# A change to a kernel

A Trainium2 kernel in Tile for eight cores. Each change is traced through the code before it is run; then its result is given, and at the end why.

## The inputs

From the reference program:

~~~python
kernel_name = 'mk_vit_tower_d1_tok_img768_r4_a7be16'
~~~

The reference program's inputs, by name, type and shape, before any split over the cores:

~~~text
x: bfloat16 [64, 3, 224, 224]
L0_tok_ln1_g: bfloat16 [768]
L0_tok_ln1_b: bfloat16 [768]
L0_tok_W: bfloat16 [768, 192]
L0_tok_b: bfloat16 [192]
L0_tok_ln2_g: bfloat16 [192]
L0_tok_ln2_b: bfloat16 [192]
L0_attn_w_qkv: bfloat16 [576, 192]
L0_attn_b_qkv: bfloat16 [576]
L0_attn_w_proj: bfloat16 [192, 192]
L0_attn_b_proj: bfloat16 [192]
L0_ffn_ln1_g: bfloat16 [192]
L0_ffn_ln1_b: bfloat16 [192]
L0_ffn_in_w: bfloat16 [576, 192]
L0_ffn_in_b: bfloat16 [576]
L0_ffn_out_w: bfloat16 [192, 192]
L0_ffn_out_b: bfloat16 [192]
L0_ffn_mlp_w1: bfloat16 [192, 768]
L0_ffn_mlp_b1: bfloat16 [768]
L0_ffn_mlp_w2: bfloat16 [768, 192]
L0_ffn_mlp_b2: bfloat16 [192]
L0_ffn_ln2_g: bfloat16 [192]
L0_ffn_ln2_b: bfloat16 [192]
L0_ffn_gate_w: bfloat16 [4, 192]
L0_ffn_gate_b: bfloat16 [4]
L0_ffn_exp_w1: bfloat16 [4, 192, 768]
L0_ffn_exp_b1: bfloat16 [4, 768]
L0_ffn_exp_w2: bfloat16 [4, 768, 192]
L0_ffn_exp_b2: bfloat16 [4, 192]
~~~

## The kernel

This version passes the check below.

~~~python
import concourse.bass as bass
from concourse import mybir
from concourse.masks import make_identity
F32 = mybir.dt.float32
BF = mybir.dt.bfloat16
ALU = mybir.AluOpType
ACTF = mybir.ActivationFunctionType
NG = 2
NT = 7
P = 112
D = 192
GC = NT * P
EPS = 1e-5
def input_shard_spec():
    return {"x": (("core_a", "core_b", "hbm"), None, None, None)}
class Kern:
    def __init__(self, tc, ins, outs):
        self.tc, self.nc, self.ins, self.out = tc, tc.nc, ins, outs[0]
    def tile(self, shape, dt, name):
        return self.const.tile(shape, dt, name=name)
    def mm(self, shape, dt, name):
        return self.pmm.tile(shape, dt, name=name, tag="mm")
    def load_x(self, g):
        nc = self.nc
        X = self.xp.tile([56, 3, 16, 224], BF, name=f"X{g}", tag="X")
        for b in range(4):
            src = self.ins["x"][4 * g + b].rearrange("c (h q) w -> h c (q w)", q=16)
            (nc.sync if b % 2 == 0 else nc.scalar).dma_start(out=X[14 * b:14 * b + 14].rearrange("h c q w -> h c (q w)"), in_=src)
        return X
    def row_bcast(self, name, n=P):
        t = self.tile([n, D], BF, name=f"bc_{name}")
        self.nc.gpsimd.dma_start(out=t[:], in_=self.ins[name][None, :].to_broadcast([n, D]))
        return t
    def setup(self):
        nc, ins = self.nc, self.ins
        self.ident = self.tile([128, 128], BF, "ident")
        make_identity(nc, self.ident[:])
        self.ones = self.tile([128, 128], BF, "ones")
        nc.vector.memset(self.ones[:], 1.0)
        self.mhalf = self.tile([P, NT], F32, "mhalf")
        nc.vector.memset(self.mhalf[:], -0.5)
        self.tri = self.tile([P, NT, 4, 4], F32, "tri")
        nc.vector.memset(self.tri[:], 0.0)
        for e in range(1, 4):
            nc.vector.memset(self.tri[:, :, e, 0:e], 1.0)
        wtg = self.hp.tile([128, 2, 6, D], BF, name="wtg", tag="hT")
        wt, wg = wtg[:, 0], wtg[:, 1]
        nc.sync.dma_start(out=wt.rearrange("r (ph c) e -> r ph c e", ph=2),
                          in_=ins["L0_tok_W"][:, :].rearrange("(ph r c) e -> r ph c e", ph=2, c=3))
        g1 = self.tile([128, 6], BF, "g1")
        b1 = self.tile([128, 6], BF, "b1")
        for t, n in ((g1, "L0_tok_ln1_g"), (b1, "L0_tok_ln1_b")):
            nc.gpsimd.dma_start(out=t[:].rearrange("r (ph c) -> r ph c", ph=2),
                                in_=ins[n][:].rearrange("(ph r c) -> r ph c", ph=2, c=3))
        nc.vector.tensor_tensor(out=wg, in0=wt, in1=g1[:].unsqueeze(2).to_broadcast([128, 6, D]), op=ALU.mult)
        b1bc = self.tmp.tile([128, 6, P], BF, name="b1bc")
        nc.vector.tensor_copy(out=b1bc[:], in_=b1[:].unsqueeze(2).to_broadcast([128, 6, P]))
        ps = self.mm([128, 2, D], F32, "ps_c")
        for i in range(6):
            nc.tensor.matmul(ps[:, 0, :], lhsT=self.ones[:], rhs=wg[:, i, :], start=i == 0, stop=i == 5)
        for i in range(6):
            nc.tensor.matmul(ps[:P, 1, :], lhsT=b1bc[:, i, :], rhs=wt[:, i, :], start=i == 0, stop=i == 5)
        cs = self.tmp.tile([128, D], F32, name="cs")
        nc.scalar.mul(cs[:], ps[:, 0, :], 1.0 / 768)
        self.wc = self.tile([128, 6, D + 1], BF, "wc")
        nc.vector.tensor_tensor(out=self.wc[:, :, 0:D], in0=wg, in1=cs[:].unsqueeze(1).to_broadcast([128, 6, D]), op=ALU.subtract)
        nc.vector.memset(self.wc[:, :, D:D + 1], 1.0)
        tb = self.row_bcast("L0_tok_b")
        self.cbc = self.tile([P, D], F32, "cbc")
        nc.vector.tensor_tensor(out=self.cbc[:], in0=ps[:P, 1, :], in1=tb[:], op=ALU.add)
        self.g2 = self.row_bcast("L0_tok_ln2_g")
        self.b2 = self.row_bcast("L0_tok_ln2_b")
    def setup_attn(self, l):
        nc, ins = self.nc, self.ins
        wq, bq, wp, bp = (("L0_attn_w_qkv", "L0_attn_b_qkv", "L0_attn_w_proj", "L0_attn_b_proj") if l == 1 else
                          ("L0_ffn_in_w", "L0_ffn_in_b", "L0_ffn_out_w", "L0_ffn_out_b"))
        nat = self.tmp.tile([96, 6, D], BF, name=f"nat{l}", tag="nat")
        nc.sync.dma_start(out=nat[:], in_=ins[wq][:, :].rearrange("(a r) k -> r a k", r=96))
        natp = self.tmp.tile([96, 2, D], BF, name=f"natp{l}", tag="natp")
        nc.sync.dma_start(out=natp[:], in_=ins[wp][:, :].rearrange("(a r) k -> r a k", r=96))
        wqk = self.tile([97, 2, 2, 12, 32], BF, f"wqk{l}")
        wv = self.tile([97, 2, 12, 16], BF, f"wv{l}")
        nc.gpsimd.memset(wqk[:], 0.0)
        order = "k (d h) -> k h d" if l == 1 else "k (h d) -> k h d"
        for kk in range(2):
            ps = self.mm([96, 576], BF, "ps_w")
            for a in range(6):
                nc.tensor.transpose(ps[:, a * 96:(a + 1) * 96], nat[:, a, kk * 96:(kk + 1) * 96], self.ident[:96, :96])
            for s in range(3):
                src = ps[:, s * D:(s + 1) * D].rearrange(order, h=12)
                dst = wv[:96, kk] if s == 2 else wqk[:96, kk, s, :, 0:16]
                nc.vector.tensor_copy(out=dst, in_=src)
        bt = self.tmp.tile([97, 576], BF, name=f"bt{l}", tag="bt")
        nc.gpsimd.dma_start(out=bt[96:97, :], in_=ins[bq][None, :])
        for s in range(3):
            src = bt[96:97, s * D:(s + 1) * D].rearrange(order, h=12)
            dst = wv[96:97, 1] if s == 2 else wqk[96:97, 1, s, :, 0:16]
            nc.vector.tensor_copy(out=dst, in_=src)
        nc.vector.memset(wqk[96:97, 1, 1, :, 16:17], 1.0)
        wpt = self.tile([97, 2, D], BF, f"wpt{l}")
        ps = self.mm([96, 2, D], BF, "ps_wp")
        for kk in range(2):
            for o in range(2):
                nc.tensor.transpose(ps[:, kk, o * 96:(o + 1) * 96], natp[:, o, kk * 96:(kk + 1) * 96], self.ident[:96, :96])
        nc.vector.tensor_copy(out=wpt[:96], in_=ps[:])
        nc.gpsimd.dma_start(out=wpt[96:97, 1, :], in_=ins[bp][None, :])
        return wqk, wv, wpt
    def setup_ffn(self):
        nc, ins = self.nc, self.ins
        w1 = self.tile([97, 2, 5, 768], BF, "w1")
        w2 = self.tile([128, 5, 6, D], BF, "w2")
        for kk in range(2):
            nc.sync.dma_start(out=w1[:96, kk, 4, :], in_=ins["L0_ffn_mlp_w1"][kk * 96:(kk + 1) * 96, :])
            nc.sync.dma_start(out=w1[:96, kk, 0:4, :], in_=ins["L0_ffn_exp_w1"][:, kk * 96:(kk + 1) * 96, :].rearrange("e k h -> k e h"))
        nc.gpsimd.dma_start(out=w1[96:97, 1, 4, :], in_=ins["L0_ffn_mlp_b1"][None, :])
        nc.gpsimd.dma_start(out=w1[96:97, 1, 0:4, :], in_=ins["L0_ffn_exp_b1"][:, :][None, :, :])
        nc.sync.dma_start(out=w2[:, 4], in_=ins["L0_ffn_mlp_w2"][:, :].rearrange("(m r) e -> r m e", r=128))
        for e in range(4):
            nc.sync.dma_start(out=w2[:, e], in_=ins["L0_ffn_exp_w2"][e].rearrange("(m r) e -> r m e", r=128))
        self.w1, self.w2 = w1, w2
        gn = self.tile([4, D], BF, "gn")
        nc.gpsimd.dma_start(out=gn[:], in_=ins["L0_ffn_gate_w"][:, :])
        self.gw = self.tile([97, 2, 4], BF, "gw")
        ps = self.mm([96, 2, 4], BF, "ps_g")
        for kk in range(2):
            nc.tensor.transpose(ps[:, kk, :], gn[:, kk * 96:(kk + 1) * 96], self.ident[:4, :4])
        nc.vector.tensor_copy(out=self.gw[:96], in_=ps[:])
        nc.gpsimd.dma_start(out=self.gw[96:97, 1, :], in_=ins["L0_ffn_gate_b"][None, :])
        self.eb2 = self.tile([4, D], BF, "eb2")
        nc.gpsimd.dma_start(out=self.eb2[:], in_=ins["L0_ffn_exp_b2"][:, :])
        self.mb2 = self.row_bcast("L0_ffn_mlp_b2")
        self.aff = {}
        for k in (1, 2):
            g = self.tile([96, 2, 2], BF, f"aff{k}")
            nc.gpsimd.dma_start(out=g[:, 0, :], in_=ins[f"L0_ffn_ln{k}_g"][:].rearrange("(a r) -> r a", r=96))
            nc.gpsimd.dma_start(out=g[:, 1, :], in_=ins[f"L0_ffn_ln{k}_b"][:].rearrange("(a r) -> r a", r=96))
            gf = self.tile([96, 2, 2], F32, f"afff{k}")
            nc.vector.tensor_copy(out=gf[:], in_=g[:])
            self.aff[k] = gf
    def rsqrt(self, out, var, eps):
        nc = self.nc
        nc.gpsimd.tensor_scalar(out=out, in0=var, scalar1=eps, scalar2=None, op0=ALU.add)
        nc.gpsimd.tensor_tensor(out=out, in0=out, in1=self.mhalf[:], op=ALU.pow)
    def stats(self, src, name):
        nc = self.nc
        st = self.work.tile([P, NT, 6], F32, name=f"st_{name}", tag="st")
        mv = self.work.tile([P, NT, 2], F32, name=f"mv_{name}", tag="mv")
        for t in range(NT):
            nc.vector.bn_stats(out=st[:, t, :], in_=src[:, t, :])
            nc.vector.bn_aggr(out=mv[:, t, :], in_=st[:, t, :])
        return mv
    def apply(self, dst, src, mean, rstd):
        for t in range(NT):
            self.nc.vector.tensor_scalar(out=dst[:, t, :], in0=src[:, t, :], scalar1=mean[:, t:t + 1] if not isinstance(mean, bass.AP) else mean[:, t:t + 1],
                                         scalar2=rstd[:, t:t + 1], op0=ALU.subtract, op1=ALU.mult)
    def flip(self, src, name, aff=None, img=False):
        nc = self.nc
        xT = self.xt.tile([97, 2, GC], BF, name=f"xT_{name}", tag="xT")
        nc.gpsimd.memset(xT[96:97, 1, :], 1.0)
        for kk in range(2):
            ps = self.mm([96, GC], BF, f"psT_{name}")
            for t in range(NT):
                nc.tensor.transpose(ps[:, t * P:(t + 1) * P], src[:, t, kk * 96:(kk + 1) * 96], self.ident[:P, :P])
            dst, sp = xT[:96, kk, :], ps[:]
            if img:
                dst = dst.rearrange("k (b u h) -> k u b h", b=4, h=14)
                sp = sp.rearrange("k (u b h) -> k u b h", b=4, h=14)
            if aff is None:
                nc.vector.tensor_copy(out=dst, in_=sp)
            else:
                nc.vector.tensor_scalar(out=dst, in0=sp, scalar1=aff[:, 0, kk:kk + 1], scalar2=aff[:, 1, kk:kk + 1],
                                        op0=ALU.mult, op1=ALU.add)
        return xT
    def tok(self, g):
        nc = self.nc
        X = self.load_x(g)
        yr = self.big.tile([P, NT, D + 2], F32, name=f"yr{g}", tag="b1")
        for t in range(NT):
            ps = self.mm([128, 6, P], BF, "psX")
            for wh in range(2):
                w = 7 * wh + t
                xs = self.work.tile([56, 768], BF, name="xs", tag="xs", bufs=4)
                nc.vector.tensor_copy(out=xs[:].rearrange("p (a w) -> p a w", w=16), in_=X[:, :, :, w * 16:(w + 1) * 16].rearrange("p c q w -> p (c q) w"))
                for ph in range(2):
                    for c in range(3):
                        nc.tensor.transpose(ps[:, ph * 3 + c, 56 * wh:56 * wh + 56], xs[:, c * 256 + ph * 128:c * 256 + (ph + 1) * 128], self.ident[:56, :56])
            xk = self.work.tile([128, 6, P], BF, name="xk", tag="xk")
            nc.vector.tensor_copy(out=xk[:], in_=ps[:])
            sq = self.work.tile([128, 6, P], BF, name="sq", tag="sq")
            nc.scalar.activation(out=sq[:], in_=ps[:], func=ACTF.Square)
            py = self.mm([P, D + 2], F32, "py")
            for i in range(6):
                nc.tensor.matmul(py[:, 0:D + 1], lhsT=xk[:, i, :], rhs=self.wc[:, i, :], start=i == 0, stop=i == 5)
            for i in range(6):
                nc.tensor.matmul(py[:, D + 1:D + 2], lhsT=sq[:, i, :], rhs=self.ones[:, 0:1], start=i == 0, stop=i == 5)
            nc.scalar.copy(yr[:, t, :], py[:])
        m = self.work.tile([P, NT], F32, name=f"m{g}", tag="m")
        rs = self.work.tile([P, NT], F32, name=f"rs{g}", tag="rs")
        nc.vector.tensor_scalar(out=m[:], in0=yr[:, :, D], scalar1=1.0 / 768, scalar2=None, op0=ALU.mult)
        nc.vector.tensor_tensor(out=m[:], in0=m[:], in1=m[:], op=ALU.mult)
        nc.vector.scalar_tensor_tensor(out=rs[:], in0=yr[:, :, D + 1], scalar=1.0 / 768, in1=m[:], op0=ALU.mult, op1=ALU.subtract)
        self.rsqrt(rs[:], rs[:], EPS)
        y = yr[:, :, 0:D]
        for t in range(NT):
            nc.vector.scalar_tensor_tensor(out=y[:, t, :], in0=yr[:, t, 0:D], scalar=rs[:, t:t + 1], in1=self.cbc[:], op0=ALU.mult, op1=ALU.add)
        mv = self.stats(y, f"y{g}")
        rs2 = self.work.tile([P, NT], F32, name=f"rs2{g}", tag="rs")
        self.rsqrt(rs2[:], mv[:, :, 1], EPS)
        z = y
        self.apply(z, y, mv[:, :, 0], rs2)
        h0 = self.tile([P, NT, D], BF, f"h0_{g}")
        nc.gpsimd.tensor_tensor(out=z, in0=z, in1=self.g2[:].unsqueeze(1).to_broadcast([P, NT, D]), op=ALU.mult)
        nc.gpsimd.tensor_tensor(out=h0[:], in0=z, in1=self.b2[:].unsqueeze(1).to_broadcast([P, NT, D]), op=ALU.add)
        return h0
    def attn(self, l, g, xT, W):
        nc = self.nc
        wqk, wv, wpt = W
        qk = [self.qkp.tile([128, 3, 4, 196], BF, name=f"qk{l}{g}{s}", tag=f"qk{s}") for s in range(2)]
        for s in range(2):
            for j in range(3):
                for ip in range(2):
                    ps = self.mm([128, 392], F32, "psqk")
                    for kk in range(2):
                        nc.tensor.matmul(ps[:], lhsT=wqk[:96 + kk, kk, s].rearrange("k h d -> k (h d)")[:, j * 128:(j + 1) * 128],
                                         rhs=xT[:96 + kk, kk, ip * 392:(ip + 1) * 392], start=kk == 0, stop=kk == 1)
                    nc.vector.tensor_copy(out=qk[s][:, j, 2 * ip:2 * ip + 2, :].rearrange("p b c -> p (b c)"), in_=ps[:])
        v = self.qkp.tile([P, 4, 2, 12, 17], BF, name=f"v{l}{g}", tag="v")
        nc.gpsimd.memset(v[:, :, :, :, 16:17], 1.0)
        for b in range(4):
            ps = self.mm([P, 2, D], F32, "psv")
            for ch in range(2):
                for kk in range(2):
                    lhs = xT[:96 + kk, kk, b * 196 + 84 * ch:b * 196 + 84 * ch + P]
                    nc.tensor.matmul(ps[:, ch, :], lhsT=lhs, rhs=wv[:96 + kk, kk].rearrange("k h d -> k (h d)"), start=kk == 0, stop=kk == 1)
            nc.vector.tensor_copy(out=v[:, b, :, :, 0:16], in_=ps[:].rearrange("p c (h d) -> p c h d", d=16))
        aT = self.qkp.tile([97, 2, NT * 2, 56], BF, name=f"aT{l}{g}", tag="aT")
        nc.gpsimd.memset(aT[96:97, 1], 1.0)
        q, k = qk
        for b in range(4):
            po = self.ppo.tile([128, 2, 12, 17], F32, name="po", tag="po")
            for j in range(3):
                for hp in range(2):
                    S = self.psS.tile([P, 2, 512], F32, name="S", tag="S")
                    for i in range(2):
                        r = 32 * (2 * hp + i)
                        for ch in range(2):
                            nc.tensor.matmul(S[:, i, ch * 196:(ch + 1) * 196], lhsT=k[r:r + 32, j, b, 84 * ch:84 * ch + 112],
                                             rhs=q[r:r + 32, j, b, :], start=True, stop=True, tile_position=(r, 0))
                    pt = self.pp.tile([P, 2, 392], BF, name="pt", tag="pt")
                    nc.scalar.activation(out=pt[:], in_=S[:, :, 0:392], func=ACTF.Exp, scale=0.25)
                    for i in range(2):
                        h = 4 * j + 2 * hp + i
                        for qc in range(2):
                            for ch in range(2):
                                kn = 84 if ch == 0 else P
                                c0 = ch * 196 + 68 * qc
                                nc.tensor.matmul(po[:, qc, h, :], lhsT=pt[:kn, i, c0:c0 + 128], rhs=v[:kn, b, ch, h, :],
                                                 start=ch == 0, stop=ch == 1, skip_group_check=True)
            rec = self.work.tile([128, 2, 12, 1], F32, name="rec", tag="rec")
            nc.vector.reciprocal(out=rec[:], in_=po[:, :, :, 16:17])
            at = self.work.tile([128, 2, 12, 16], BF, name="at", tag="at")
            nc.vector.tensor_tensor(out=at[:], in0=po[:, :, :, 0:16], in1=rec[:].to_broadcast([128, 2, 12, 16]), op=ALU.mult)
            pt = self.mm([96, 2, 2, 128], BF, "pat")
            for kk in range(2):
                for qc in range(2):
                    nc.tensor.transpose(pt[:, kk, qc, :], at[:, qc].rearrange("p h d -> p (h d)")[:, kk * 96:(kk + 1) * 96], self.ident[:])
            for qc, (u0, u1, c0) in enumerate(((0, 9, 0), (9, 14, 58))):
                nc.vector.tensor_copy(out=aT[:96, :, u0:u1, b * 14:(b + 1) * 14],
                                      in_=pt[:, :, qc, c0:c0 + 14 * (u1 - u0)].rearrange("k a (u h) -> k a u h", h=14))
        def proj(ps, t):
            for kk in range(2):
                nc.tensor.matmul(ps, lhsT=aT[:96 + kk, kk, 2 * t:2 * t + 2, :].rearrange("k u p -> k (u p)"), rhs=wpt[:96 + kk, kk, :], start=kk == 0, stop=kk == 1)
        return proj
    def add_proj(self, proj, res, out):
        for t0 in range(0, NT, 2):
            n = min(2, NT - t0)
            ps = self.mm([P, 2, D], F32, "psp")
            for i in range(n):
                proj(ps[:, i, :], t0 + i)
            self.nc.vector.tensor_tensor(out=out[:, t0:t0 + n, :], in0=ps[:, 0:n, :], in1=res[:, t0:t0 + n, :], op=ALU.add)
    def expert(self, e, xT, t0, n):
        nc = self.nc
        hT = self.hp.tile([128, 6, 4 * P], BF, name="hT", tag="hT")
        N = n * P
        for mp in range(3):
            S = self.psS.tile([128, 2, 512], F32, name="S", tag="S")
            for i in range(2):
                m = 2 * mp + i
                for kk in range(2):
                    nc.tensor.matmul(S[:, i, 0:N], lhsT=self.w1[:96 + kk, kk, e, m * 128:(m + 1) * 128],
                                     rhs=xT[:96 + kk, kk, t0 * P:t0 * P + N], start=kk == 0, stop=kk == 1)
            nc.scalar.activation(out=hT[:, 2 * mp:2 * mp + 2, 0:N], in_=S[:, :, 0:N], func=ACTF.Gelu)
        return hT
    def w2mm(self, e, hT, ps, i):
        for m in range(6):
            self.nc.tensor.matmul(ps, lhsT=hT[:, m, i * P:(i + 1) * P], rhs=self.w2[:, e, m, :], start=m == 0, stop=m == 5)
    def ffn(self, g, h1, x1):
        nc = self.nc
        chunks = ((0, 4), (4, 3))
        xT = self.flip(x1, f"m{g}")
        x1b = self.big.tile([P, NT, D], F32, name=f"x1b{g}", tag="b1")
        nc.gpsimd.tensor_tensor(out=x1b[:], in0=x1[:], in1=self.mb2[:].unsqueeze(1).to_broadcast([P, NT, D]), op=ALU.add)
        x2 = x1b
        for t0, n in chunks:
            hT = self.expert(4, xT, t0, n)
            for i in range(n):
                ps = self.mm([P, D], F32, "psm")
                self.w2mm(4, hT, ps[:], i)
                nc.vector.tensor_tensor(out=x2[:, t0 + i, :], in0=ps[:], in1=x1b[:, t0 + i, :], op=ALU.add)
        mv = self.stats(x2, f"x2{g}")
        rs = self.work.tile([P, NT], F32, name=f"rsm{g}", tag="rs")
        self.rsqrt(rs[:], mv[:, :, 1], EPS)
        xm = self.work.tile([P, NT, D], BF, name=f"xm{g}", tag="xn")
        self.apply(xm, x2, mv[:, :, 0], rs)
        xT = self.flip(xm, f"e{g}", self.aff[2])
        base = self.big.tile([P, NT, D], F32, name=f"base{g}", tag="base")
        nc.gpsimd.tensor_tensor(out=base[:], in0=x2[:], in1=h1[:], op=ALU.add)
        pg = self.mm([P, NT, 4], F32, "pg")
        for t in range(NT):
            for kk in range(2):
                nc.tensor.matmul(pg[:, t, :], lhsT=xT[:96 + kk, kk, t * P:(t + 1) * P], rhs=self.gw[:96 + kk, kk, :], start=kk == 0, stop=kk == 1)
        W = lambda n, s: self.work.tile(s, F32, name=f"{n}{g}", tag=n)
        lg = W("lg", [P, NT, 4])
        nc.vector.tensor_copy(out=lg[:], in_=pg[:])
        sh = [P, NT, 4, 4]
        le, lo = lg[:].unsqueeze(3).to_broadcast(sh), lg[:].unsqueeze(2).to_broadcast(sh)
        c1, c2 = W("c1", sh), W("c2", sh)
        nc.vector.tensor_tensor(out=c1[:], in0=lo, in1=le, op=ALU.is_gt)
        nc.vector.tensor_tensor(out=c2[:], in0=lo, in1=le, op=ALU.is_equal)
        nc.vector.tensor_tensor(out=c2[:], in0=c2[:], in1=self.tri[:], op=ALU.mult)
        nc.vector.tensor_tensor(out=c1[:], in0=c1[:], in1=c2[:], op=ALU.add)
        sel, tmp, ss = W("sel", [P, NT, 4]), W("tmp", [P, NT, 4]), W("ss", [P, NT, 1])
        nc.vector.reduce_sum(out=sel[:].unsqueeze(3), in_=c1[:], axis=mybir.AxisListType.X)
        nc.vector.tensor_scalar(out=sel[:], in0=sel[:], scalar1=1.5, scalar2=None, op0=ALU.is_lt)
        nc.vector.tensor_tensor(out=tmp[:], in0=sel[:], in1=lg[:], op=ALU.mult)
        nc.vector.reduce_sum(out=ss[:], in_=tmp[:], axis=mybir.AxisListType.X)
        nc.vector.scalar_tensor_tensor(out=tmp[:], in0=ss[:].to_broadcast([P, NT, 4]), scalar=-0.5, in1=lg[:], op0=ALU.mult, op1=ALU.add)
        nc.scalar.activation(out=tmp[:], in_=tmp[:], func=ACTF.Tanh)
        nc.vector.tensor_scalar(out=tmp[:], in0=tmp[:], scalar1=0.5, scalar2=0.5, op0=ALU.mult, op1=ALU.add)
        gt = W("gt", [P, NT, 4])
        nc.vector.tensor_tensor(out=gt[:], in0=tmp[:], in1=sel[:], op=ALU.mult)
        gb = self.work.tile([P, NT, 4], BF, name=f"gb{g}", tag="gb")
        nc.vector.tensor_copy(out=gb[:], in_=gt[:])
        pgt = self.mm([4, GC], BF, "pgt")
        for t in range(NT):
            nc.tensor.transpose(pgt[:, t * P:(t + 1) * P], gb[:, t, :], self.ident[:P, :P])
        gT = self.work.tile([4, GC], BF, name=f"gT{g}", tag="gT")
        nc.vector.tensor_copy(out=gT[:], in_=pgt[:])
        for t0 in range(0, NT, 2):
            n = min(2, NT - t0)
            ps = self.mm([P, 2, D], F32, "psb")
            for i in range(n):
                nc.tensor.matmul(ps[:, i, :], lhsT=gT[:, (t0 + i) * P:(t0 + i + 1) * P], rhs=self.eb2[:], start=True, stop=True)
            nc.vector.tensor_tensor(out=base[:, t0:t0 + n, :], in0=ps[:, 0:n, :], in1=base[:, t0:t0 + n, :], op=ALU.add)
        res = self.tile([P, NT, D], BF, f"res{g}")
        for t0, n in chunks:
            for e in range(4):
                hT = self.expert(e, xT, t0, n)
                for i in range(n):
                    ps = self.mm([P, D], F32, "pse")
                    self.w2mm(e, hT, ps[:], i)
                    t = t0 + i
                    nc.vector.scalar_tensor_tensor(out=(res if e == 3 else base)[:, t, :], in0=ps[:], scalar=gt[:, t, e:e + 1],
                                                   in1=base[:, t, :], op0=ALU.mult, op1=ALU.add)
        return res
    def share(self, g, res):
        nc, tc = self.nc, self.tc
        every = self.xp.tile([P, 8, NT * D], BF, name=f"every{g}", tag="X")
        with tc.collective(replica_groups=[list(range(8))], shared_outs=[every[:]], sems=1) as cc:
            (recv,) = cc.sems
            inc = cc.remote_dma_broadcast_einops(every[:], res[:].rearrange("p t e -> p (t e)"), remote_sem=recv, repeat="R p f -> S p R f")
            cc.wait_inc(recv, 16, acquire=[every[:]])
        for r in range(8):
            for wh in range(2):
                out = self.out[8 * r + 4 * g:8 * r + 4 * g + 4].rearrange("b (h w t) e -> w (b h) (t e)", w=2, t=NT)[wh]
                (nc.sync if wh == 0 else nc.scalar).dma_start(out=out, in_=every[56 * wh:56 * wh + 56, r])
    def run(self):
        nc, tc = self.nc, self.tc
        with (tc.sbuf_pool(name="const", bufs=1) as self.const, tc.sbuf_pool(name="xp", bufs=2) as self.xp,
              tc.sbuf_pool(name="work", bufs=2) as self.work, tc.sbuf_pool(name="tmp", bufs=1) as self.tmp, tc.sbuf_pool(name="big", bufs=1) as self.big, tc.sbuf_pool(name="xt", bufs=2) as self.xt,
              tc.sbuf_pool(name="qkp", bufs=2) as self.qkp, tc.sbuf_pool(name="pp", bufs=4) as self.pp,
              tc.sbuf_pool(name="hp", bufs=2) as self.hp,
              tc.psum_pool(name="psS", bufs=2) as self.psS, tc.psum_pool(name="pmm", bufs=3) as self.pmm,
              tc.psum_pool(name="ppo", bufs=1) as self.ppo):
            self.setup()
            h0 = [self.tok(0)]
            W1 = self.setup_attn(1)
            h0.append(self.tok(1))
            W2 = self.setup_attn(2)
            self.setup_ffn()
            st = [dict(h0=h0[g]) for g in range(NG)]
            for stage in (self.layer1, self.layer2):
                for g in range(NG):
                    stage(g, st[g], W1 if stage == self.layer1 else W2)
            for g in range(NG):
                self.share(g, self.ffn(g, st[g]["h1"], st[g]["x1"]))
    def layer1(self, g, s, W):
        nc = self.nc
        mv = self.stats(s["h0"], f"h0{g}")
        rs = self.work.tile([P, NT], F32, name=f"rsa{g}", tag="rs")
        self.rsqrt(rs[:], mv[:, :, 1], EPS)
        xn = self.work.tile([P, NT, D], BF, name=f"xa{g}", tag="xn")
        self.apply(xn, s["h0"], mv[:, :, 0], rs)
        proj = self.attn(1, g, self.flip(xn, f"a{g}", img=True), W)
        s["h1"] = self.tile([P, NT, D], BF, f"h1_{g}")
        self.add_proj(proj, s["h0"], s["h1"])
    def layer2(self, g, s, W):
        nc = self.nc
        h1 = s["h1"]
        mv = self.stats(h1, f"h1{g}")
        rs = self.work.tile([P, NT], F32, name=f"rsb{g}", tag="rs")
        self.rsqrt(rs[:], mv[:, :, 1], EPS)
        x = self.work.tile([P, NT, D], BF, name=f"x{g}", tag="x")
        self.apply(x, h1, mv[:, :, 0], rs)
        r2 = self.work.tile([P, NT], F32, name=f"r2{g}", tag="r2")
        nc.vector.tensor_tensor(out=r2[:], in0=rs[:], in1=rs[:], op=ALU.mult)
        nc.vector.tensor_tensor(out=r2[:], in0=r2[:], in1=mv[:, :, 1], op=ALU.mult)
        self.rsqrt(r2[:], r2[:], EPS)
        nc.vector.tensor_tensor(out=r2[:], in0=r2[:], in1=rs[:], op=ALU.mult)
        xn = self.work.tile([P, NT, D], BF, name=f"xb{g}", tag="xn")
        self.apply(xn, h1, mv[:, :, 0], r2)
        proj = self.attn(2, g, self.flip(xn, f"b{g}", self.aff[1], img=True), W)
        s["x1"] = self.work.tile([P, NT, D], BF, name=f"x1{g}", tag="x1")
        self.add_proj(proj, x, s["x1"])
def kernel(tc, ins, outs):
    Kern(tc, ins, outs).run()
~~~

## The check

Each version is built for the chip and then run in the instruction-level simulator with its race detector on. The run must end, and the outputs must be finite and agree with the reference within bounds. A version can fail by a data race, a semaphore race, a deadlock, NaN or inf, wrong values, a read of memory that it has not written, or a refusal by the build. The simulator fills memory that was never written with NaN and refuses most reads of bytes that still belong to an earlier tile. Tile gives a tile its slot at its first write; tiles of one tag take their slots in the order in which the code first writes them, while other ready work may be reordered; a deadlock over slots is found when the kernel is built. The race detector takes semaphore waits and drains, with what follows from them, as order. Queue order serves between TensorE's matmuls and transposes, except in the row-tile case below; on another engine it does not order a compute instruction's write after an earlier compute instruction's read, whatever the distance. It also counts as data races, when nothing orders them, two engines on one PSUM bank and 32-partition quadrant, reads included; two matmuls from different row tiles of one tiling mode into one bank and quadrant; and two Pool instructions in which different Q7 cores both read or both write the same 16 partitions, the cores being counted from each operand's start partition. A wait on an engine's compute instruction covers its earlier compute instructions. Most reads of SBUF or PSUM bytes last written under another tensor's name are refused, padding included.

## Change 1, to the kernel above

~~~diff
--- before.py
+++ after.py
@@ -11,6 +11,7 @@
 D = 192
 GC = NT * P
 EPS = 1e-5
+CHUNKS = ((0, 4), (4, 3))
 def input_shard_spec():
     return {"x": (("core_a", "core_b", "hbm"), None, None, None)}
 class Kern:
@@ -20,12 +21,15 @@
         return self.const.tile(shape, dt, name=name)
     def mm(self, shape, dt, name):
         return self.pmm.tile(shape, dt, name=name, tag="mm")
-    def load_x(self, g):
-        nc = self.nc
-        X = self.xp.tile([56, 3, 16, 224], BF, name=f"X{g}", tag="X")
-        for b in range(4):
-            src = self.ins["x"][4 * g + b].rearrange("c (h q) w -> h c (q w)", q=16)
-            (nc.sync if b % 2 == 0 else nc.scalar).dma_start(out=X[14 * b:14 * b + 14].rearrange("h c q w -> h c (q w)"), in_=src)
+    def load_x(self):
+        X = self.xp.tile([120, 3, 16, 224], BF, name="X", tag="X")
+        for g in range(NG):
+            for b in range(4):
+                src = self.ins["x"][4 * g + b].rearrange("c (h q) w -> h c (q w)", q=16)
+                lo = 64 * g + 14 * b
+                self.nc.sync.dma_start(out=X[lo:lo + 14].rearrange("h c q w -> h c (q w)"), in_=src)
+        self.nc.scalar.dma_start(out=X[56:64].rearrange("h c q w -> h c (q w)"),
+                                 in_=self.ins["x"][0].rearrange("c (h q) w -> h c (q w)", q=16)[0:8])
         return X
     def row_bcast(self, name, n=P):
         t = self.tile([n, D], BF, name=f"bc_{name}")
@@ -45,7 +49,7 @@
             nc.vector.memset(self.tri[:, :, e, 0:e], 1.0)
         wtg = self.hp.tile([128, 2, 6, D], BF, name="wtg", tag="hT")
         wt, wg = wtg[:, 0], wtg[:, 1]
-        nc.sync.dma_start(out=wt.rearrange("r (ph c) e -> r ph c e", ph=2),
+        nc.scalar.dma_start(out=wt.rearrange("r (ph c) e -> r ph c e", ph=2),
                           in_=ins["L0_tok_W"][:, :].rearrange("(ph r c) e -> r ph c e", ph=2, c=3))
         g1 = self.tile([128, 6], BF, "g1")
         b1 = self.tile([128, 6], BF, "b1")
@@ -75,12 +79,11 @@
         wq, bq, wp, bp = (("L0_attn_w_qkv", "L0_attn_b_qkv", "L0_attn_w_proj", "L0_attn_b_proj") if l == 1 else
                           ("L0_ffn_in_w", "L0_ffn_in_b", "L0_ffn_out_w", "L0_ffn_out_b"))
         nat = self.tmp.tile([96, 6, D], BF, name=f"nat{l}", tag="nat")
-        nc.sync.dma_start(out=nat[:], in_=ins[wq][:, :].rearrange("(a r) k -> r a k", r=96))
+        nc.scalar.dma_start(out=nat[:], in_=ins[wq][:, :].rearrange("(a r) k -> r a k", r=96))
         natp = self.tmp.tile([96, 2, D], BF, name=f"natp{l}", tag="natp")
-        nc.sync.dma_start(out=natp[:], in_=ins[wp][:, :].rearrange("(a r) k -> r a k", r=96))
-        wqk = self.tile([97, 2, 2, 12, 32], BF, f"wqk{l}")
+        nc.scalar.dma_start(out=natp[:], in_=ins[wp][:, :].rearrange("(a r) k -> r a k", r=96))
+        wqk = self.tile([97, 2, 2, 12, 16], BF, f"wqk{l}")
         wv = self.tile([97, 2, 12, 16], BF, f"wv{l}")
-        nc.gpsimd.memset(wqk[:], 0.0)
         order = "k (d h) -> k h d" if l == 1 else "k (h d) -> k h d"
         for kk in range(2):
             ps = self.mm([96, 576], BF, "ps_w")
@@ -88,15 +91,14 @@
                 nc.tensor.transpose(ps[:, a * 96:(a + 1) * 96], nat[:, a, kk * 96:(kk + 1) * 96], self.ident[:96, :96])
             for s in range(3):
                 src = ps[:, s * D:(s + 1) * D].rearrange(order, h=12)
-                dst = wv[:96, kk] if s == 2 else wqk[:96, kk, s, :, 0:16]
+                dst = wv[:96, kk] if s == 2 else wqk[:96, kk, s]
                 nc.vector.tensor_copy(out=dst, in_=src)
         bt = self.tmp.tile([97, 576], BF, name=f"bt{l}", tag="bt")
         nc.gpsimd.dma_start(out=bt[96:97, :], in_=ins[bq][None, :])
         for s in range(3):
             src = bt[96:97, s * D:(s + 1) * D].rearrange(order, h=12)
-            dst = wv[96:97, 1] if s == 2 else wqk[96:97, 1, s, :, 0:16]
+            dst = wv[96:97, 1] if s == 2 else wqk[96:97, 1, s]
             nc.vector.tensor_copy(out=dst, in_=src)
-        nc.vector.memset(wqk[96:97, 1, 1, :, 16:17], 1.0)
         wpt = self.tile([97, 2, D], BF, f"wpt{l}")
         ps = self.mm([96, 2, D], BF, "ps_wp")
         for kk in range(2):
@@ -140,90 +142,112 @@
     def rsqrt(self, out, var, eps):
         nc = self.nc
         nc.gpsimd.tensor_scalar(out=out, in0=var, scalar1=eps, scalar2=None, op0=ALU.add)
-        nc.gpsimd.tensor_tensor(out=out, in0=out, in1=self.mhalf[:], op=ALU.pow)
-    def stats(self, src, name):
-        nc = self.nc
-        st = self.work.tile([P, NT, 6], F32, name=f"st_{name}", tag="st")
-        mv = self.work.tile([P, NT, 2], F32, name=f"mv_{name}", tag="mv")
-        for t in range(NT):
-            nc.vector.bn_stats(out=st[:, t, :], in_=src[:, t, :])
-            nc.vector.bn_aggr(out=mv[:, t, :], in_=st[:, t, :])
-        return mv
-    def apply(self, dst, src, mean, rstd):
-        for t in range(NT):
-            self.nc.vector.tensor_scalar(out=dst[:, t, :], in0=src[:, t, :], scalar1=mean[:, t:t + 1] if not isinstance(mean, bass.AP) else mean[:, t:t + 1],
-                                         scalar2=rstd[:, t:t + 1], op0=ALU.subtract, op1=ALU.mult)
-    def flip(self, src, name, aff=None, img=False):
-        nc = self.nc
+        nc.gpsimd.tensor_tensor(out=out, in0=out, in1=self.mhalf[:, 0:out.shape[-1]], op=ALU.pow)
+    def stats(self, src, t0, n, want_var=False):
+        nc = self.nc
+        st = self.work.tile([P, 4, 6], F32, name="st", tag="st")
+        mv = self.work.tile([P, 4, 2], F32, name="mv", tag="mv", bufs=4)
+        for i in range(n):
+            nc.vector.bn_stats(out=st[:, i, :], in_=src[:, t0 + i, :])
+            nc.vector.bn_aggr(out=mv[:, i, :], in_=st[:, i, :])
+        rs = self.work.tile([P, 4], F32, name="rstd", tag="rstd", bufs=4)
+        self.rsqrt(rs[:, 0:n], mv[:, 0:n, 1], EPS)
+        return (mv[:, :, 0], rs) if not want_var else (mv[:, :, 0], rs, mv[:, :, 1])
+    def apply(self, dst, d0, src, t0, n, mean, rstd):
+        for i in range(n):
+            self.nc.vector.tensor_scalar(out=dst[:, d0 + i, :], in0=src[:, t0 + i, :], scalar1=mean[:, i:i + 1],
+                                         scalar2=rstd[:, i:i + 1], op0=ALU.subtract, op1=ALU.mult)
+    def new_xT(self, name):
         xT = self.xt.tile([97, 2, GC], BF, name=f"xT_{name}", tag="xT")
-        nc.gpsimd.memset(xT[96:97, 1, :], 1.0)
+        self.nc.gpsimd.memset(xT[96:97, 1, :], 1.0)
+        return xT
+    def flip(self, xT, src, s0, t0, n, aff=None, img=False):
+        nc = self.nc
         for kk in range(2):
-            ps = self.mm([96, GC], BF, f"psT_{name}")
-            for t in range(NT):
-                nc.tensor.transpose(ps[:, t * P:(t + 1) * P], src[:, t, kk * 96:(kk + 1) * 96], self.ident[:P, :P])
-            dst, sp = xT[:96, kk, :], ps[:]
+            ps = self.mm([96, 4 * P], BF, "psT")
+            for i in range(n):
+                nc.tensor.transpose(ps[:, i * P:(i + 1) * P], src[:, s0 + i, kk * 96:(kk + 1) * 96], self.ident[:P, :P])
+            dst, sp = xT[:96, kk, t0 * P:(t0 + n) * P], ps[:, 0:n * P]
             if img:
-                dst = dst.rearrange("k (b u h) -> k u b h", b=4, h=14)
+                dst = xT[:96, kk, :].rearrange("k (b u h) -> k u b h", b=4, h=14)[:, 2 * t0:2 * (t0 + n)]
                 sp = sp.rearrange("k (u b h) -> k u b h", b=4, h=14)
             if aff is None:
                 nc.vector.tensor_copy(out=dst, in_=sp)
             else:
                 nc.vector.tensor_scalar(out=dst, in0=sp, scalar1=aff[:, 0, kk:kk + 1], scalar2=aff[:, 1, kk:kk + 1],
                                         op0=ALU.mult, op1=ALU.add)
-        return xT
-    def tok(self, g):
-        nc = self.nc
-        X = self.load_x(g)
-        yr = self.big.tile([P, NT, D + 2], F32, name=f"yr{g}", tag="b1")
-        for t in range(NT):
-            ps = self.mm([128, 6, P], BF, "psX")
-            for wh in range(2):
-                w = 7 * wh + t
-                xs = self.work.tile([56, 768], BF, name="xs", tag="xs", bufs=4)
-                nc.vector.tensor_copy(out=xs[:].rearrange("p (a w) -> p a w", w=16), in_=X[:, :, :, w * 16:(w + 1) * 16].rearrange("p c q w -> p (c q) w"))
-                for ph in range(2):
-                    for c in range(3):
-                        nc.tensor.transpose(ps[:, ph * 3 + c, 56 * wh:56 * wh + 56], xs[:, c * 256 + ph * 128:c * 256 + (ph + 1) * 128], self.ident[:56, :56])
-            xk = self.work.tile([128, 6, P], BF, name="xk", tag="xk")
-            nc.vector.tensor_copy(out=xk[:], in_=ps[:])
-            sq = self.work.tile([128, 6, P], BF, name="sq", tag="sq")
-            nc.scalar.activation(out=sq[:], in_=ps[:], func=ACTF.Square)
-            py = self.mm([P, D + 2], F32, "py")
-            for i in range(6):
-                nc.tensor.matmul(py[:, 0:D + 1], lhsT=xk[:, i, :], rhs=self.wc[:, i, :], start=i == 0, stop=i == 5)
-            for i in range(6):
-                nc.tensor.matmul(py[:, D + 1:D + 2], lhsT=sq[:, i, :], rhs=self.ones[:, 0:1], start=i == 0, stop=i == 5)
-            nc.scalar.copy(yr[:, t, :], py[:])
-        m = self.work.tile([P, NT], F32, name=f"m{g}", tag="m")
-        rs = self.work.tile([P, NT], F32, name=f"rs{g}", tag="rs")
-        nc.vector.tensor_scalar(out=m[:], in0=yr[:, :, D], scalar1=1.0 / 768, scalar2=None, op0=ALU.mult)
-        nc.vector.tensor_tensor(out=m[:], in0=m[:], in1=m[:], op=ALU.mult)
-        nc.vector.scalar_tensor_tensor(out=rs[:], in0=yr[:, :, D + 1], scalar=1.0 / 768, in1=m[:], op0=ALU.mult, op1=ALU.subtract)
-        self.rsqrt(rs[:], rs[:], EPS)
-        y = yr[:, :, 0:D]
-        for t in range(NT):
-            nc.vector.scalar_tensor_tensor(out=y[:, t, :], in0=yr[:, t, 0:D], scalar=rs[:, t:t + 1], in1=self.cbc[:], op0=ALU.mult, op1=ALU.add)
-        mv = self.stats(y, f"y{g}")
-        rs2 = self.work.tile([P, NT], F32, name=f"rs2{g}", tag="rs")
-        self.rsqrt(rs2[:], mv[:, :, 1], EPS)
-        z = y
-        self.apply(z, y, mv[:, :, 0], rs2)
-        h0 = self.tile([P, NT, D], BF, f"h0_{g}")
-        nc.gpsimd.tensor_tensor(out=z, in0=z, in1=self.g2[:].unsqueeze(1).to_broadcast([P, NT, D]), op=ALU.mult)
-        nc.gpsimd.tensor_tensor(out=h0[:], in0=z, in1=self.b2[:].unsqueeze(1).to_broadcast([P, NT, D]), op=ALU.add)
+    def tok(self, X):
+        nc = self.nc
+        E = self.tile([120, 288], F32, "E")
+        nc.gpsimd.memset(E[:], 0.0)
+        nc.vector.tensor_copy(out=E[:, P:P + 120], in_=self.ident[:120, :120])
+        ssq = self.tile([120, 2 * NT], F32, "ssq")
+        yr = [self.big.tile([P, NT, D + 1], F32, name=f"yr{g}", tag="b1") for g in range(NG)]
+        h0 = [self.tile([P, NT, D], BF, f"h0_{g}") for g in range(NG)]
+        for t0, n in CHUNKS:
+            for t in range(t0, t0 + n):
+                xk = self.work.tile([128, NG, 6, P], BF, name="xk", tag="xk")
+                for wh in range(2):
+                    w = NT * wh + t
+                    pix = X[:, :, :, w * 16:(w + 1) * 16].rearrange("p c q w -> p (c q) w")
+                    xs = self.work.tile([120, 768], BF, name="xs", tag="xs", bufs=3)
+                    nc.vector.tensor_copy(out=xs[:].rearrange("p (a w) -> p a w", w=16), in_=pix)
+                    sq = self.work.tile([120, 768], BF, name="sq", tag="sq", bufs=1)
+                    nc.scalar.activation(out=sq[:], in_=xs[:], func=ACTF.Square, accum_out=ssq[:, w:w + 1])
+                    ps = self.mm([128, 6, 120], BF, "psX")
+                    for ph in range(2):
+                        for c in range(3):
+                            nc.tensor.transpose(ps[:, ph * 3 + c, :], xs[:, c * 256 + ph * 128:c * 256 + (ph + 1) * 128], self.ident[:120, :120])
+                    for g in range(NG):
+                        eng = nc.vector.tensor_copy if g == 0 else nc.scalar.copy
+                        eng(xk[:, g, :, 56 * wh:56 * wh + 56], ps[:, :, 64 * g:64 * g + 56])
+                py = self.psS.tile([P, NG, 512], F32, name="py", tag="S")
+                for g in range(NG):
+                    for i in range(6):
+                        nc.tensor.matmul(py[:, g, 0:D + 1], lhsT=xk[:, g, i, :], rhs=self.wc[:, i, :], start=i == 0, stop=i == 5)
+                    nc.vector.tensor_copy(out=yr[g][:, t, :], in_=py[:, g, 0:D + 1])
+            for g in range(NG):
+                pq = self.mm([P, NT], F32, "pq")
+                lo = 64 * g
+                for wh in range(2):
+                    c0 = P + lo - 56 * wh
+                    nc.tensor.matmul(pq[:, 0:n], lhsT=E[lo:lo + 56, c0:c0 + P], rhs=ssq[lo:lo + 56, NT * wh + t0:NT * wh + t0 + n],
+                                     start=wh == 0, stop=wh == 1)
+                m = self.work.tile([P, NT], F32, name="m", tag="m")
+                rs = self.work.tile([P, NT], F32, name="rs", tag="rs")
+                sl = slice(t0, t0 + n)
+                nc.vector.tensor_scalar(out=m[:, 0:n], in0=yr[g][:, sl, D], scalar1=1.0 / 768, scalar2=None, op0=ALU.mult)
+                nc.vector.tensor_tensor(out=m[:, 0:n], in0=m[:, 0:n], in1=m[:, 0:n], op=ALU.mult)
+                nc.vector.scalar_tensor_tensor(out=rs[:, 0:n], in0=pq[:, 0:n], scalar=1.0 / 768, in1=m[:, 0:n], op0=ALU.mult, op1=ALU.subtract)
+                self.rsqrt(rs[:, 0:n], rs[:, 0:n], EPS)
+                y = yr[g][:, :, 0:D]
+                for t in range(t0, t0 + n):
+                    nc.vector.scalar_tensor_tensor(out=y[:, t, :], in0=y[:, t, :], scalar=rs[:, t - t0:t - t0 + 1], in1=self.cbc[:], op0=ALU.mult, op1=ALU.add)
+                z = self.work.tile([P, 4, D], BF, name="z", tag="z")
+                mean, rs2 = self.stats(y, t0, n)
+                self.apply(z, 0, y, t0, n, mean, rs2)
+                bc = lambda v: v[:].unsqueeze(1).to_broadcast([P, n, D])
+                nc.vector.tensor_tensor(out=z[:, 0:n, :], in0=z[:, 0:n, :], in1=bc(self.g2), op=ALU.mult)
+                nc.vector.tensor_tensor(out=h0[g][:, sl, :], in0=z[:, 0:n, :], in1=bc(self.b2), op=ALU.add)
         return h0
     def attn(self, l, g, xT, W):
         nc = self.nc
         wqk, wv, wpt = W
-        qk = [self.qkp.tile([128, 3, 4, 196], BF, name=f"qk{l}{g}{s}", tag=f"qk{s}") for s in range(2)]
-        for s in range(2):
-            for j in range(3):
+        q = self.qkp.tile([96, 2, GC], BF, name=f"q{l}{g}", tag="q")
+        k = self.qkp.tile([97, 2, GC], BF, name=f"k{l}{g}", tag="k")
+        nc.gpsimd.memset(k[96:97], 1.0)
+        for s, dst in ((0, q), (1, k)):
+            for m in range(2):
                 for ip in range(2):
-                    ps = self.mm([128, 392], F32, "psqk")
+                    ps = self.mm([96, 392], F32, "psqk")
                     for kk in range(2):
-                        nc.tensor.matmul(ps[:], lhsT=wqk[:96 + kk, kk, s].rearrange("k h d -> k (h d)")[:, j * 128:(j + 1) * 128],
+                        nc.tensor.matmul(ps[:], lhsT=wqk[:96 + kk, kk, s].rearrange("k h d -> k (h d)")[:, m * 96:(m + 1) * 96],
                                          rhs=xT[:96 + kk, kk, ip * 392:(ip + 1) * 392], start=kk == 0, stop=kk == 1)
-                    nc.vector.tensor_copy(out=qk[s][:, j, 2 * ip:2 * ip + 2, :].rearrange("p b c -> p (b c)"), in_=ps[:])
+                    nc.vector.tensor_copy(out=dst[:96, m, ip * 392:(ip + 1) * 392], in_=ps[:])
+            if s == 0:
+                qm = self.qm[g]
+                for i in range(6):
+                    nc.sync.dma_start(out=qm[16 * i:16 * i + 16, :, i, :], in_=q[16 * i:16 * i + 16])
         v = self.qkp.tile([P, 4, 2, 12, 17], BF, name=f"v{l}{g}", tag="v")
         nc.gpsimd.memset(v[:, :, :, :, 16:17], 1.0)
         for b in range(4):
@@ -235,26 +259,23 @@
             nc.vector.tensor_copy(out=v[:, b, :, :, 0:16], in_=ps[:].rearrange("p c (h d) -> p c h d", d=16))
         aT = self.qkp.tile([97, 2, NT * 2, 56], BF, name=f"aT{l}{g}", tag="aT")
         nc.gpsimd.memset(aT[96:97, 1], 1.0)
-        q, k = qk
         for b in range(4):
             po = self.ppo.tile([128, 2, 12, 17], F32, name="po", tag="po")
-            for j in range(3):
-                for hp in range(2):
+            for m in range(2):
+                for pr in range(3):
                     S = self.psS.tile([P, 2, 512], F32, name="S", tag="S")
-                    for i in range(2):
-                        r = 32 * (2 * hp + i)
-                        for ch in range(2):
-                            nc.tensor.matmul(S[:, i, ch * 196:(ch + 1) * 196], lhsT=k[r:r + 32, j, b, 84 * ch:84 * ch + 112],
-                                             rhs=q[r:r + 32, j, b, :], start=True, stop=True, tile_position=(r, 0))
+                    for ch in range(2):
+                        nc.tensor.matmul(S[:, ch, 0:392], lhsT=k[:, m, b * 196 + 84 * ch:b * 196 + 84 * ch + P],
+                                         rhs=qm[:, m, 2 * pr:2 * pr + 2, b * 196:(b + 1) * 196], start=True, stop=True)
                     pt = self.pp.tile([P, 2, 392], BF, name="pt", tag="pt")
                     nc.scalar.activation(out=pt[:], in_=S[:, :, 0:392], func=ACTF.Exp, scale=0.25)
                     for i in range(2):
-                        h = 4 * j + 2 * hp + i
+                        h = 6 * m + 2 * pr + i
                         for qc in range(2):
                             for ch in range(2):
                                 kn = 84 if ch == 0 else P
-                                c0 = ch * 196 + 68 * qc
-                                nc.tensor.matmul(po[:, qc, h, :], lhsT=pt[:kn, i, c0:c0 + 128], rhs=v[:kn, b, ch, h, :],
+                                c0 = i * 196 + 68 * qc
+                                nc.tensor.matmul(po[:, qc, h, :], lhsT=pt[:kn, ch, c0:c0 + 128], rhs=v[:kn, b, ch, h, :],
                                                  start=ch == 0, stop=ch == 1, skip_group_check=True)
             rec = self.work.tile([128, 2, 12, 1], F32, name="rec", tag="rec")
             nc.vector.reciprocal(out=rec[:], in_=po[:, :, :, 16:17])
@@ -296,24 +317,25 @@
             self.nc.tensor.matmul(ps, lhsT=hT[:, m, i * P:(i + 1) * P], rhs=self.w2[:, e, m, :], start=m == 0, stop=m == 5)
     def ffn(self, g, h1, x1):
         nc = self.nc
-        chunks = ((0, 4), (4, 3))
-        xT = self.flip(x1, f"m{g}")
+        xT = self.new_xT(f"m{g}")
+        for t0, n in CHUNKS:
+            self.flip(xT, x1, t0, t0, n)
         x1b = self.big.tile([P, NT, D], F32, name=f"x1b{g}", tag="b1")
         nc.gpsimd.tensor_tensor(out=x1b[:], in0=x1[:], in1=self.mb2[:].unsqueeze(1).to_broadcast([P, NT, D]), op=ALU.add)
         x2 = x1b
-        for t0, n in chunks:
+        xTe = self.new_xT(f"e{g}")
+        xm = self.work.tile([P, NT, D], BF, name=f"xm{g}", tag="xn")
+        for t0, n in CHUNKS:
             hT = self.expert(4, xT, t0, n)
             for i in range(n):
                 ps = self.mm([P, D], F32, "psm")
                 self.w2mm(4, hT, ps[:], i)
                 nc.vector.tensor_tensor(out=x2[:, t0 + i, :], in0=ps[:], in1=x1b[:, t0 + i, :], op=ALU.add)
-        mv = self.stats(x2, f"x2{g}")
-        rs = self.work.tile([P, NT], F32, name=f"rsm{g}", tag="rs")
-        self.rsqrt(rs[:], mv[:, :, 1], EPS)
-        xm = self.work.tile([P, NT, D], BF, name=f"xm{g}", tag="xn")
-        self.apply(xm, x2, mv[:, :, 0], rs)
-        xT = self.flip(xm, f"e{g}", self.aff[2])
-        base = self.big.tile([P, NT, D], F32, name=f"base{g}", tag="base")
+            mean, rs = self.stats(x2, t0, n)
+            self.apply(xm, t0, x2, t0, n, mean, rs)
+            self.flip(xTe, xm, t0, t0, n, self.aff[2])
+        xT = xTe
+        base = self.big.tile([P, NT, D], F32, name=f"base{g}", tag="base", bufs=1)
         nc.gpsimd.tensor_tensor(out=base[:], in0=x2[:], in1=h1[:], op=ALU.add)
         pg = self.mm([P, NT, 4], F32, "pg")
         for t in range(NT):
@@ -353,7 +375,7 @@
                 nc.tensor.matmul(ps[:, i, :], lhsT=gT[:, (t0 + i) * P:(t0 + i + 1) * P], rhs=self.eb2[:], start=True, stop=True)
             nc.vector.tensor_tensor(out=base[:, t0:t0 + n, :], in0=ps[:, 0:n, :], in1=base[:, t0:t0 + n, :], op=ALU.add)
         res = self.tile([P, NT, D], BF, f"res{g}")
-        for t0, n in chunks:
+        for t0, n in CHUNKS:
             for e in range(4):
                 hT = self.expert(e, xT, t0, n)
                 for i in range(n):
@@ -377,15 +399,20 @@
     def run(self):
         nc, tc = self.nc, self.tc
         with (tc.sbuf_pool(name="const", bufs=1) as self.const, tc.sbuf_pool(name="xp", bufs=2) as self.xp,
-              tc.sbuf_pool(name="work", bufs=2) as self.work, tc.sbuf_pool(name="tmp", bufs=1) as self.tmp, tc.sbuf_pool(name="big", bufs=1) as self.big, tc.sbuf_pool(name="xt", bufs=2) as self.xt,
+              tc.sbuf_pool(name="work", bufs=2) as self.work, tc.sbuf_pool(name="tmp", bufs=1) as self.tmp, tc.sbuf_pool(name="big", bufs=2) as self.big, tc.sbuf_pool(name="xt", bufs=2) as self.xt,
               tc.sbuf_pool(name="qkp", bufs=2) as self.qkp, tc.sbuf_pool(name="pp", bufs=4) as self.pp,
               tc.sbuf_pool(name="hp", bufs=2) as self.hp,
               tc.psum_pool(name="psS", bufs=2) as self.psS, tc.psum_pool(name="pmm", bufs=3) as self.pmm,
               tc.psum_pool(name="ppo", bufs=1) as self.ppo):
+            X = self.load_x()
             self.setup()
-            h0 = [self.tok(0)]
+            h0 = self.tok(X)
             W1 = self.setup_attn(1)
-            h0.append(self.tok(1))
+            self.qm = []
+            for g in range(NG):
+                qm = self.xp.tile([97, 2, 6, GC], BF, name=f"qm{g}", tag="X")
+                nc.gpsimd.memset(qm[:], 0.0)
+                self.qm.append(qm)
             W2 = self.setup_attn(2)
             self.setup_ffn()
             st = [dict(h0=h0[g]) for g in range(NG)]
@@ -395,31 +422,33 @@
             for g in range(NG):
                 self.share(g, self.ffn(g, st[g]["h1"], st[g]["x1"]))
     def layer1(self, g, s, W):
-        nc = self.nc
-        mv = self.stats(s["h0"], f"h0{g}")
-        rs = self.work.tile([P, NT], F32, name=f"rsa{g}", tag="rs")
-        self.rsqrt(rs[:], mv[:, :, 1], EPS)
+        h0 = s["h0"]
         xn = self.work.tile([P, NT, D], BF, name=f"xa{g}", tag="xn")
-        self.apply(xn, s["h0"], mv[:, :, 0], rs)
-        proj = self.attn(1, g, self.flip(xn, f"a{g}", img=True), W)
+        xT = self.new_xT(f"a{g}")
+        for t0, n in CHUNKS:
+            mean, rs = self.stats(h0, t0, n)
+            self.apply(xn, t0, h0, t0, n, mean, rs)
+            self.flip(xT, xn, t0, t0, n, img=True)
+        proj = self.attn(1, g, xT, W)
         s["h1"] = self.tile([P, NT, D], BF, f"h1_{g}")
-        self.add_proj(proj, s["h0"], s["h1"])
+        self.add_proj(proj, h0, s["h1"])
     def layer2(self, g, s, W):
         nc = self.nc
         h1 = s["h1"]
-        mv = self.stats(h1, f"h1{g}")
-        rs = self.work.tile([P, NT], F32, name=f"rsb{g}", tag="rs")
-        self.rsqrt(rs[:], mv[:, :, 1], EPS)
         x = self.work.tile([P, NT, D], BF, name=f"x{g}", tag="x")
-        self.apply(x, h1, mv[:, :, 0], rs)
-        r2 = self.work.tile([P, NT], F32, name=f"r2{g}", tag="r2")
-        nc.vector.tensor_tensor(out=r2[:], in0=rs[:], in1=rs[:], op=ALU.mult)
-        nc.vector.tensor_tensor(out=r2[:], in0=r2[:], in1=mv[:, :, 1], op=ALU.mult)
-        self.rsqrt(r2[:], r2[:], EPS)
-        nc.vector.tensor_tensor(out=r2[:], in0=r2[:], in1=rs[:], op=ALU.mult)
         xn = self.work.tile([P, NT, D], BF, name=f"xb{g}", tag="xn")
-        self.apply(xn, h1, mv[:, :, 0], r2)
-        proj = self.attn(2, g, self.flip(xn, f"b{g}", self.aff[1], img=True), W)
+        xT = self.new_xT(f"b{g}")
+        for t0, n in CHUNKS:
+            mean, rs, var = self.stats(h1, t0, n, True)
+            self.apply(x, t0, h1, t0, n, mean, rs)
+            r2 = self.work.tile([P, 4], F32, name=f"r2{g}", tag="r2")
+            nc.vector.tensor_tensor(out=r2[:, 0:n], in0=rs[:, 0:n], in1=rs[:, 0:n], op=ALU.mult)
+            nc.vector.tensor_tensor(out=r2[:, 0:n], in0=r2[:, 0:n], in1=var[:, 0:n], op=ALU.mult)
+            self.rsqrt(r2[:, 0:n], r2[:, 0:n], EPS)
+            for i in range(n):
+                nc.vector.tensor_scalar(out=xn[:, t0 + i, :], in0=x[:, t0 + i, :], scalar1=r2[:, i:i + 1], scalar2=None, op0=ALU.mult)
+            self.flip(xT, xn, t0, t0, n, self.aff[1], img=True)
+        proj = self.attn(2, g, xT, W)
         s["x1"] = self.work.tile([P, NT, D], BF, name=f"x1{g}", tag="x1")
         self.add_proj(proj, x, s["x1"])
 def kernel(tc, ins, outs):
~~~

### Trace

1. The diff, hunk by hunk.
- `CHUNKS` becomes a module constant.
- `load_x` fills one tile `X` [120,3,16,224] for both groups: rows 0–55, 64–119, and filler 56–63.
- `wt`, `nat` and `natp` loads move to the scalar queue.
- `wqk` shrinks to 16 columns a head; its zero memset and column-16 memset go.
- `rsqrt` slices `mhalf`; `stats`, `apply` and `flip` work on chunks; `new_xT` appears.
- `tok` handles both groups: `E`, `ssq`, `xk` [128,2,6,112], `py` in tag `S`, `pq` in tag `mm`, bf16 `z`.
- `attn` uses `q`, `k` and block-diagonal `qm` instead of 32-row slices with `tile_position`.
- `ffn`, `layer1` and `layer2` are chunked; `layer2` forms `xn` from `x`.
- `run`: `big` gets 2 buffers, `base` keeps 1, and `qm0` and `qm1` take tag `X`.

2. `X` coverage. For g=0, b=0 `lo`=0; b=3 gives rows 42–55. For g=1, b=0 gives 64–77; b=3 gives 106–119. The scalar DMA writes 56–63 from `[0:8]` of 14 image rows. All 120 rows are written before `xs` reads them, so no NaN enters the 120-row transposes.

3. The pixel path. `w = NT * wh + t` runs 0, 7, 1, 8, … 6, 13, and `pix` ends at column 224. `ps` [128,6,120] bf16 is 1440 B, one bank; each 120-element output starts at a multiple of 240 B with an even count, satisfying the pairing rule for 2-byte transposes. Columns `64 * g:64 * g + 56` skip the filler. For wh=0 and wh=1 the copies fill `xk` columns 0–55 and 56–111. VectorE and ScalarE both read this bank: is that a collision? Both read the same tile, and Tile serialises two engines on one bank within a tensor. Closed.

4. `py` [112,2,512] F32 puts each group in its own bank. The six matmuls for g write 193 columns, and VectorE copies those 193 into `yr[g]`; column D holds the sum because `wc` column D is 1. Every column later read is written.

5. `ssq` and `E`. ScalarE's accumulator output writes column w on 120 rows. `E[p, 112+p]`=1. With `c0 = P + lo - 56 * wh`, a one appears at m = p − lo + 56·wh. For lo=0, wh=1: c0=56, p=0 gives m=56. For lo=64, wh=0: c0=176, p=64 gives m=0, and the slice ends at 288, the width. The right side is `ssq` columns 0–3 and 7–10, then 4–6 and 11–13. The sums land on the correct tokens.

6. Are those fp32 matmuls legal? K=56 at partition 0 or 64 fits a 64-row tile, and both operands start on the same partition. The Trainium skill's TensorE page takes the row tile from the operands' start partitions, and 64 is allowed. Both operands are fp32, which a matmul loads itself. Do the two row tiles meet in one bank? The g=0 and g=1 `pq` tiles are consecutive in `mm` with three slots, hence likely in different banks; inside one `pq` both matmuls share the row tile. Reuse of a bank waits for VectorE's read of `pq`, which follows its matmuls. No row-tile conflict.

7. Statistics. `m`=(sum/768)², `rs`=sumsq/768−m, over n columns only; `mhalf[:, 0:out.shape[-1]]` is then n wide. The second chunk uses n=3 at `sl`=4:7 and `rs` index t−4. `mv` and `rstd` have four slots and are read shortly after writing. `z` is written for n rows and only those are read. The bf16 `z` adds one rounding before bf16 `h0`, comparable to rounding already there.

8. `wqk` without memset. Rows 0–95 get all 12×16 entries for both `kk` and both s. Row 96 is written at kk=1 only, and `wqk[:96 + kk, kk, s]` reads it only there. The removed column-16 one multiplied a zero query column. Nothing unwritten is read.

9. `qm`. Column m·96+r of the projection is head 6m+r//16, dimension r%16. The DMA `qm[16 * i:16 * i + 16, :, i, :]` has shape [16,2,784] on both sides and fills head 6m+i's block. The rest of 97 rows stays zero from the memset. `k[96:97]` is ones, `qm` row 96 is zero: product 0. So the 97-row contraction keeps just the selected head. In `layer2` the same blocks are rewritten and the zeros remain; Tile orders the rewrite after earlier reads. Each DMA reads `q` after all four copies into it.

10. Score shapes. `rhs` is [97,2,196], N=392; the last key slice is 588+84+112=784. `S[:, ch, 0:392]` uses one bank per ch. `c0 = i * 196 + 68 * qc` at i=1, qc=1 is 264, ending at 392. `pt[:kn, ch]` pairs with `v[:kn, b, ch, h]`, h=6m+2pr+i covering 0–11. For each (qc,h) ch=0 starts and ch=1 immediately adds, so a later start clearing the bank's bits harms no unfinished sum.

11. `flip` with img. A token in tile t is 56·wh+14b+h, so u=2t+wh; the destination slice `2 * t0:2 * (t0 + n)` is 0:8 then 8:14. It matches `proj`'s `2 * t`.

12. `layer2`: r2=rsqrt(var·rs²+eps), `xn`=x·r2, the second normalisation of an almost zero-mean x. Values agree within bf16 rounding. In `ffn`, both chunks reach `xm` and `xTe` before `pg` reads, and the row-96 ones come from `new_xT`.

13. Slots. Tag `X`: X, qm0, qm1, every0, every1. qm0 takes the second slot, qm1 waits for X's last read in `tok`, which needs no qm. every0 comes after `ffn(0)`, beyond both `layer2` calls. Tag `b1`: both `yr` live at once, so two slots are needed and given. Tag `xT` in `ffn` holds m and e, two slots. No circular wait.

14. SBUF bytes: const 55288, xp 43008, work 38968, tmp 6336, big 2·5404+5376=16184, xt 6272, qkp 25344, pp 6272, hp 10752; total 208424. Against about 208 KiB, 4568 B remain. Modest per-tile padding is absorbed; a coarse rounding would be the only concern. PSUM stays 4+3+1 banks.

15. Pool: is a cross-core clash introduced? `k[96:97]` starts at 96 in every tenant of its slot, so the same core writes it there; against Pool writes that start at 0, such as the `v` memset, it is the kind of pair that the `aT[96:97, 1]` memset already makes in the version that passes. The in-place `rsqrt` pair starts at partition 0 throughout. Likely closed.

16. Forecast. No fault was followed to a failure. The riskiest new access is the fp32 `pq` pair on row tiles 0 and 64, closed by separate `mm` tiles per g; next is the narrow SBUF margin. A pass is expected.

Verdict before the run: it passes the check (chance of passing: 80 in 100).

### Result

The version passed the check.

## Why change 1 passed

A near version read memory that it had not written, or went out of bounds:

~~~text
concourse.bass_interp.WorkerFailure: Worker process crashed during simulation: 1 (exit code 1), 2 (exit code 1), 3 (exit code 1), 4 (exit code 1), 5 (exit code 1), 6 (exit code 1), 7 (exit code 1), 8 (exit code 1)
Worker 1 raised RuntimeError: Attempt to read data for sbuf tensor X_130 (id: 6) accessed memory that's partially uninitialized
(The other workers' errors are in this exception's `raised`, and on stderr.)
~~~

From that version to this one:

~~~diff
--- before.py
+++ after.py
@@ -29,4 +29,6 @@
                 lo = 64 * g + 14 * b
                 self.nc.sync.dma_start(out=X[lo:lo + 14].rearrange("h c q w -> h c (q w)"), in_=src)
+        self.nc.scalar.dma_start(out=X[56:64].rearrange("h c q w -> h c (q w)"),
+                                 in_=self.ins["x"][0].rearrange("c (h q) w -> h c (q w)", q=16)[0:8])
         return X
     def row_bcast(self, name, n=P):
~~~

The easiest place to break is the eight filler rows. `load_x` allocates `X` as `[120, 3, 16, 224]`, and the group loads at `lo = 64 * g + 14 * b` write only rows 0–55 and 64–119. In `tok`, `pix = X[:, :, :, w * 16:(w + 1) * 16]` reads all 120 partitions, so rows 56–63 are read too.

The line that keeps this right is the added `self.nc.scalar.dma_start(out=X[56:64]...` with source `[0:8]` of 14 image rows. Its values are dropped later: `ps[:, :, 64 * g:64 * g + 56]` and the `E[lo:lo + 56, ...]` slices skip rows 56–63.

The near version lacks only that DMA, and its message says that a read of `X_130` "accessed memory that's partially uninitialized". The reader is not named; likely it is the first `tensor_copy` of `pix` into `xs`. The deciding rule comes from the check and the message: for most reads, bytes must be written before they are read, even if the result is discarded.

The rest holds as well. `qm` is zeroed over 97 rows before the blocks of `q` are placed, so row 96 of ones in `k` adds nothing. The `pq` matmuls of the two groups start at partitions 0 and 64 but write separate `mm` tiles.

On a chip. No chip run of this version is shown, and a pass in the simulator leaves that open.

The trace in hindsight. Step 2 decided it: it counted rows 0–55, 64–119 and 56–63 and closed them with the scalar DMA.

Step 14 is false. "const 55288" should be 56824, so the "208424" total is 209960 and "4568 B remain" is about 2,900 B, unpadded, against about 212,800 B. The conclusion that it fits still stands, and the pass settles the open doubt about padding.

Step 7 miscounts too: the bf16 `z` adds two roundings before `h0`, not one, because `apply` writes it and the multiply by `bc(self.g2)` writes it again, where both results were fp32 before. The pass shows that the values stay within bounds.

The pass also settles, for the simulator, the legality of the fp32 `pq` matmuls at partition 64. The riskiest access named at the end was `pq`; the near version's run shows the filler rows as the spot that really broke.

To carry over. When two groups are merged into one tile with a gap for alignment, check that something writes the gap rows before any full-height read, even if their results are later discarded.
